# A change to a kernel

A Trainium2 kernel in raw Bass for eight cores. Each change is traced through the code before it is run; then its result is given, and at the end why.

## The inputs

From the reference program:

~~~python
kernel_name = 'mk_flamingo_gated_d1_seqx_r4_6cda47'
~~~

The reference program's inputs, by name, type and shape, before any split over the cores:

~~~text
x: float32 [16, 256, 512]
ctx_2048: float32 [16, 256, 512]
g_xattn: float32 [1]
g_ffn: float32 [1]
L0_xattn_time_decay: float32 [512]
L0_xattn_time_first: float32 [512]
L0_ffn_gate_w: float32 [8, 512]
L0_ffn_wd: float32 [8, 128, 512]
L0_ffn_bd: float32 [8, 128]
L0_ffn_wu: float32 [8, 512, 128]
L0_ffn_bu: float32 [8, 512]
L0_ffn_ws_d: float32 [128, 512]
L0_ffn_bs_d: float32 [128]
L0_ffn_ws_u: float32 [512, 128]
L0_ffn_bs_u: float32 [512]
~~~

## The kernel

This version passes the check below. Parts that the changes do not touch are left out, as marked.

~~~python
import numpy as np
import concourse.bass as bass
from concourse import mybir
from contextlib import ExitStack
B, T, C = 16, 256, 512
NE, BOT = 8, 128
P = 128
CORES = 8
ROWS = B * T // CORES
NT = ROWS // P
TILES_PER_SEQ = T // P
NC = C // P
NH = NE + 1
NG, PER_G = 3, 3
GROUP_H = PER_G * BOT
GROUP = [NE + GROUP_H, GROUP_H, GROUP_H]
GROUP_AT = [0, NC * GROUP[0], NC * (GROUP[0] + GROUP[1])]
WD_COLS = NC * sum(GROUP)
SLOT = P + 1
KB = 64
SPLIT_UP = 3
EPS = 1e-5
O_ID = 0
O_TD = O_ID + P
O_TF = O_TD + NC
O_GX = O_TF + NC
O_IOTA = O_GX + 2
N_SMALL = O_IOTA + NE
def build(nc, x, ctx, smalls, bias_up, bias_down, w_down, w_up, out):
    F32, F32R, U32 = mybir.dt.float32, mybir.dt.float32r, mybir.dt.uint32
    ACT = mybir.ActivationFunctionType
    ALU = mybir.AluOpType
    EXP_TANH, LN_EXP, GELU_TANH = "exp_and_others", "natural_log_exp_and_others", "gelu_and_others"
# ... lines 34 to 37 left out
    with stack:
        def sb(name, shape, dt=F32):
            return stack.enter_context(nc.sbuf_tensor(name, shape, dt))
        def ps(name, shape):
            return stack.enter_context(nc.psum_tensor(name, shape, F32))
        def sem(name):
            return stack.enter_context(nc.semaphore(name))
# ... lines 45 to 50 left out
        bu_raw = sb("bu_raw", [KB, C])
        bu = sb("bu", [P, C], F32R)
        bd_raw = sb("bd_raw", [NH, BOT])
        bd_hi, bd_lo = sb("bd_hi", [NH, BOT], F32R), sb("bd_lo", [NH, BOT], F32R)
        bd = sb("bd", [P, sum(GROUP)], F32R)
        pm = sb("pm", [P, P], F32R)
        sm = sb("sm", [P, N_SMALL])
# ... lines 58 to 66 left out
        act_h = sb("act_h", [P, NG, PER_G, BOT])
# ... lines 68 to 71 left out
        rate, decay = sb("rate", [P, NC]), sb("decay", [P, NC])
        s_old, s_new = sb("s_old", [P, NC]), sb("s_new", [P, NC])
        th2, tg = sb("th2", [P, 2]), sb("tg", [P, 2])
# ... lines 75 to 82 left out
        first, both = sb("first", [P, NT, NE]), sb("both", [P, NT, 2, NE])
        share = sb("share", [P, NT, NH])
# ... lines 85 to 94 left out
        def wd_pair(w, g, half):
            at, n = GROUP_AT[g] + 2 * half * GROUP[g], 2 * GROUP[g]
            return w[:, at:at + n]
# ... lines 98 to 100 left out
        HALVES, WHOLE = [(0, 2), (2, NC)], [(0, NC)]
        PARTS = [HALVES] + [WHOLE] * (NT - 1)
        CUTS = [HALVES] * NT
# ... lines 104 to 106 left out
        def parts_to(t, part=-1):
            return count_to(PARTS, t, part)
        def cuts_to(t, part=-1):
# ... lines 110 to 112 left out
        small_in, bu_in, bd_in = sem("small_in"), sem("bu_in"), sem("bd_in")
# ... lines 114 to 122 left out
        bu_zero, bu_hi_done, bu_done = sem("bu_zero"), sem("bu_hi_done"), sem("bu_done")
        bd_zero, bd_hi_done, bd_lo_done, bd_done = sem("bd_zero"), sem("bd_hi_done"), sem("bd_lo_done"), sem("bd_done")
        pm_done, comb_zero, parts_zero = sem("pm_done"), sem("comb_zero"), sem("parts_zero")
        u_split, tanh_done, tg_done = sem("u_split"), sem("tanh_done"), sem("tg_done")
        decay_step, scales_done, decay_row_done = sem("decay_step"), sem("scales_done"), sem("decay_row_done")
# ... lines 128 to 132 left out
        pv_done, pT_done = sem("pv_done"), sem("pT_done")
        sc_done, carry_done, scan_done, nd_done = sem("sc_done"), sem("carry_done"), sem("scan_done"), sem("nd_done")
        ln_done, r0_done, dr_done, r1_done = sem("ln_done"), sem("r0_done"), sem("dr_done"), sem("r1_done")
        y_done, yT_done, x1_done = sem("y_done"), sem("yT_done"), sem("x1_done")
        bn2_done, mv2_done, ve2_done = sem("bn2_done"), sem("mv2_done"), sem("ve2_done")
        rs2_done = sem("rs2_done")
        norm_done, normT_done = sem("norm_done"), sem("normT_done")
        n_hi_done, n_lo_done = sem("n_hi_done"), sem("n_lo_done")
        down_done, gate_step, th_done = sem("down_done"), sem("gate_step"), sem("th_done")
        parts_step, combT_sb = sem("parts_step"), sem("combT_sb")
        gelu_done, scale_done, hT_done = sem("gelu_done"), sem("scale_done"), sem("hT_done")
        h_out_done, h_lo_done = sem("h_out_done"), sem("h_lo_done")
        up_done, fin_done = sem("up_done"), sem("fin_done")
        GS = 8
        block = stack.enter_context(nc.Block())
        @block.sync
        def _(sp):
            def load_x(t):
                sp.dma_start(xs[:, t, :], x_d[t]).then_inc(x_in[t], 16)
            def load_ctx(t):
                sp.dma_start(cv[:, t, :], ctx_d[t]).then_inc(ctx_in[t], 16)
            def load_down(g):
                at = slice(GROUP_AT[g], GROUP_AT[g] + NC * GROUP[g])
                sp.dma_start(wd_raw[:, at], w_down[:, at]).then_inc(wd_in[g], 16)
            def load_up(g):
                at = slice(PER_G * g, PER_G * (g + 1))
                sp.dma_start(wu_raw[:, at, :].rearrange("p n c -> p (n c)"),
                             w_up[:, PER_G * g * C:PER_G * (g + 1) * C]).then_inc(wu_in[g], 16)
            load_x(0)
            sp.dma_start(sm[:, :], smalls).then_inc(small_in, 16)
            load_ctx(0)
            load_x(1)
            load_ctx(1)
            sp.dma_start(bd_raw[:, :], bias_down).then_inc(bd_in, 16)
            load_down(0)
            sp.dma_start(bu_raw[:, :], bias_up).then_inc(bu_in, 16)
            load_down(2)
            load_x(2)
            load_down(1)
            load_ctx(2)
            load_up(0)
            load_up(1)
            sp.wait_ge(down_done, NG)
            load_up(2)
            load_x(3)
            load_ctx(3)
            for t in range(NT):
                sp.wait_ge(fin_done, t + 1)
                sp.dma_start(out_d[t], xs[:, t, :]).then_inc(out_done[t], 16)
            for t in range(NT):
                sp.wait_ge(out_done[t], 16)
        @block.tensor
        def _(pe):
            def keep_warm(n):
                for _ in range(n):
                    nc.tensor.matmul(up_ps[:, 0:P], ident, ident, start=True, stop=True)
            def front_part(t, half, k):
                src = (cv, pk)[k]
                for c in (2 * half, 2 * half + 1):
                    last = nc.tensor.transpose(front_ps[:, c, k, :], src[:, t, c * P:(c + 1) * P], ident)
                return last
            def transpose_first():
                for half in range(2):
                    pe.wait_ge(p_done, half + 1)
                    front_part(0, half, 1)
                for half in range(2):
                    pe.wait_ge(pv_done, half + 1)
                    front_part(0, half, 0).then_inc(pT_done, 1)
            def transpose_front(t, half):
                pe.wait_ge(nd_done, NC * (t - 1) + 2 * half + 2)
                pe.wait_ge(pv_done, parts_to(t))
                front_part(t, half, 1)
                front_part(t, half, 0).then_inc(pT_done, 1)
            def transpose_y(t):
                if t >= 1:
                    pe.wait_ge(gelu_done, NG * (t - 1) + 2)
                for part, (a, b) in enumerate(CUTS[t]):
                    pe.wait_ge(y_done, cuts_to(t, part))
                    for c in range(a, b):
                        last = nc.tensor.transpose(down_ps[:, 1, c * P:(c + 1) * P], nd[:, t % 2, c, 0, 0:P], ident)
                last.then_inc(yT_done, 1)
            def transpose_normed(t):
                pe.wait_ge(norm_done, t + 1)
                if t >= 1:
                    pe.wait_ge(gelu_done, NG * (t - 1) + 3)
                for c in range(NC):
                    last = nc.tensor.transpose(down_ps[:, 2, c * P:(c + 1) * P], normed[:, c * P:(c + 1) * P], ident)
                last.then_inc(normT_done, 1)
            def add_bias(g):
                nc.tensor.matmul(down_ps[:, g, 0:GROUP[g]], pm[:, :], group_bias(g), start=False, stop=True) \
                    .then_inc(down_done, 1)
            def down_high(t, g):
                acc = down_ps[:, g, 0:GROUP[g]]
                if t >= 1:
                    pe.wait_ge(gelu_done, NG * (t - 1) + g + 1)
                if g == 0 and t >= 1:
                    pe.wait_ge(gate_step, GS * (t - 1) + 1)
                if g == 1:
                    pe.wait_ge(x1_done, t + 1)
                if g == 2:
                    pe.wait_ge(n_lo_done, t + 1)
                if t == 0:
                    pe.wait_ge(wd_hi_done[g], 2)
                for c in range(NC):
                    pe.wait_ge(n_hi_done, parts_to(t, c // 2 if len(PARTS[t]) > 1 else 0))
                    nc.tensor.matmul(acc, n_hi[:, c, :], wd_at(wd_hi, g, c), start=(c == 0), stop=False)
            def down_low(t, g):
                acc = down_ps[:, g, 0:GROUP[g]]
                pe.wait_ge(n_lo_done, t + 1)
                for c in range(NC):
                    nc.tensor.matmul(acc, n_lo[:, c, :], wd_at(wd_hi, g, c), start=False, stop=False)
                for c in range(NC):
                    if g == NG - 1 and c == NC // 2:
                        transpose_h(t, 0)
                    if t == 0 and g < NG - 1:
                        pe.wait_ge(wd_lo_done, NC * g + c + 1)
                    elif t == 0 and c == 0:
                        pe.wait_ge(wd_sum_done, 16)
                    nc.tensor.matmul(acc, n_hi[:, c, :], wd_at(wd_lo, g, c), start=False, stop=False)
                if t == 0 and g == 0:
                    pe.wait_ge(bd_done, 32)
                    pe.wait_ge(pm_done, 2)
                add_bias(g)
            def transpose_h(t, g):
                j = NG * t + g
                pe.wait_ge(scale_done, j + 1)
                if j >= 2:
                    pe.wait_ge(h_out_done, j - 1)
                    if (j - 2) // NG >= SPLIT_UP:
                        pe.wait_ge(h_lo_done, low_to((j - 2) // NG, (j - 2) % NG))
                for i in range(PER_G):
                    last = nc.tensor.transpose(hT_ps[:, j % 2, i * P:(i + 1) * P], act_h[:, g, i, :], ident)
                last.then_inc(hT_done, 1)
            def transpose_shares(t):
                pe.wait_ge(parts_step, 2 * t + 2)
                pe.wait_ge(h_out_done, NG * t + 1)
                if t >= SPLIT_UP:
                    pe.wait_ge(h_lo_done, low_to(t, 0))
                nc.tensor.transpose(hT_ps[0:KB, t % 2, GROUP_H:GROUP_H + P],
                                    parts[:, t, :, :].rearrange("p k e -> p (k e)").bitcast(F32),
                                    ident)
            def add_shares(t):
                pe.wait_ge(combT_sb, t + 1)
                if t == 0:
                    pe.wait_ge(bu_done, 1)
                nc.tensor.matmul(up_ps[:, :], combT[:, :], bu[:, :], start=False, stop=False)
            def up_plain(t, i):
                g = i // PER_G
                pe.wait_ge(h_out_done, NG * t + g + 1)
                if i == 0 and t >= 1:
                    pe.wait_ge(fin_done, t)
                if t == 0:
                    pe.wait_ge(wu_in[g], 16)
                if i == NH - 1:
                    add_shares(t)
                mm = nc.tensor.matmul(up_ps[:, :], h_all[:, i, :], wu_raw[:, i, :], start=(i == 0), stop=(i == NH - 1))
                if i % PER_G == PER_G - 1:
                    mm.then_inc(up_done, 1)
            def up(t, g):
                j = NG * t + g
                if g == 0:
                    pe.wait_ge(fin_done, t)
                pe.wait_ge(h_out_done, j + 1)
                at = range(PER_G * g, PER_G * (g + 1))
                if t == SPLIT_UP:
                    pe.wait_ge(wu_hi_done, PER_G * (g + 1))
                for i in at:
                    nc.tensor.matmul(up_ps[:, :], h_hi[:, i, :], wu_hi[:, i, :], start=(i == 0), stop=False)
                pe.wait_ge(h_lo_done, low_to(t, g))
                for i in at:
                    nc.tensor.matmul(up_ps[:, :], h_lo[:, i, :], wu_hi[:, i, :], start=False, stop=False)
                if g == NG - 1:
                    add_shares(t)
                if t == SPLIT_UP:
                    pe.wait_ge(wu_lo_done[g], 16)
                for i in at:
                    last = nc.tensor.matmul(up_ps[:, :], h_hi[:, i, :], wu_lo[:, i, :], start=False,
                                            stop=(i == NH - 1))
                last.then_inc(up_done, 1)
            pe.wait_ge(small_in, 16)
            keep_warm(4)
            transpose_first()
            keep_warm(26)
            transpose_y(0)
            keep_warm(13)
            transpose_normed(0)
            keep_warm(2)
            down_high(0, 0)
            down_high(0, 1)
            down_low(0, 0)
            transpose_front(1, 0)
            transpose_front(1, 1)
            down_low(0, 1)
            down_high(0, 2)
            down_low(0, 2)
            transpose_h(0, 1)
            for i in range(PER_G):
                up_plain(0, i)
            transpose_shares(0)
            transpose_h(0, 2)
            up_plain(0, 3)
            up_plain(0, 4)
            transpose_y(1)
            for i in range(5, 8):
                up_plain(0, i)
            transpose_normed(1)
            up_plain(0, 8)
            for t in range(1, NT):
                for g in range(NG):
                    if g == 1 and t + 1 < NT:
                        transpose_front(t + 1, 0)
                        transpose_front(t + 1, 1)
                    down_high(t, g)
                    down_low(t, g)
                transpose_h(t, 1)
                if t < SPLIT_UP:
                    for i in range(PER_G):
                        up_plain(t, i)
                    transpose_shares(t)
                    transpose_h(t, 2)
                    up_plain(t, 3)
                    up_plain(t, 4)
                    transpose_y(t + 1)
                    for i in range(5, 8):
                        up_plain(t, i)
                    transpose_normed(t + 1)
                    up_plain(t, 8)
                else:
                    up(t, 0)
                    transpose_shares(t)
                    transpose_h(t, 2)
                    if t + 1 < NT:
                        transpose_y(t + 1)
                    up(t, 1)
                    if t + 1 < NT:
                        transpose_normed(t + 1)
                    up(t, 2)
        @block.scalar
        def _(act):
            def exp_k(t):
                act.wait_ge(nm1_done, t + 1)
                for a, b in PARTS[t]:
                    nc.scalar.activation(pk[:, t, a * P:b * P], xs[:, t, a * P:b * P], ACT.Exp,
                                         bias=nm1[:, t:t + 1], scale=rs1[:, t:t + 1]).then_inc(p_done, 1)
            def decay_rows(half):
                at = slice(2 * half, 2 * half + 2)
                nc.scalar.activation(decay_row[:, at, :, 1:SLOT],
                                     decay[:, at].unsqueeze(2).unsqueeze(3).to_broadcast([P, 2, 2, P]),
                                     ACT.Copy).then_inc(decay_row_done, 1)
            def scan_copy(t, half):
                if t >= 2:
                    act.wait_ge(y_done, cuts_to(t - 2))
                    act.wait_ge(carry_done, t)
                act.wait_ge(pT_done, 2 * t + half + 1)
                for c in (2 * half, 2 * half + 1):
                    nc.scalar.activation(nd[:, t % 2, c, :, 1:SLOT], front_ps[:, c, :, :],
                                         ACT.Copy, scale=s_old[:, c:c + 1]).then_inc(sc_done, 1)
            def reciprocals(t, part):
                a, b = CUTS[t][part]
                act.wait_ge(nd_done, NC * t + b)
                if t >= 2:
                    act.wait_ge(y_done, cuts_to(t - 2))
                nc.scalar.activation(recip[:, t % 2, a:b, :], nd[:, t % 2, a:b, 1, 0:P], ACT.Ln).then_inc(ln_done, 1)
                act.wait_ge(ln_done, cuts_to(t, part))
                nc.scalar.activation(recip[:, t % 2, a:b, :], recip[:, t % 2, a:b, :], ACT.Exp,
                                     scale=-1.0).then_inc(r0_done, 1)
            def norm_hi(t):
                act.wait_ge(normT_done, t + 1)
                if t >= 1:
                    act.wait_ge(down_done, NG * t)
                for a, b in PARTS[t]:
                    nc.scalar.activation(n_hi[:, a:b, :].rearrange("p c n -> p (c n)"),
                                         down_ps[:, 2, a * P:b * P], ACT.Copy).then_inc(n_hi_done, 1)
            def gelu(t, g):
                j = NG * t + g
                act.wait_ge(down_done, j + 1)
                if t >= 1:
                    act.wait_ge(hT_done, j - NG + 1)
                if g == 0:
                    act.wait_ge(gate_step, GS * t + 1)
                at = GROUP[g] - GROUP_H
                nc.scalar.activation(act_h[:, g, :, :].rearrange("p i b -> p (i b)"), down_ps[:, g, at:at + GROUP_H],
                                     ACT.Gelu).then_inc(gelu_done, 1)
            def gate_tanh(t):
                act.wait_ge(gate_step, GS * t + 3)
                nc.scalar.activation(th[:, t:t + 1], gap[:, t:t + 1], ACT.Tanh, scale=-0.5).then_inc(th_done, 1)
            def h_out(t, g):
                j = NG * t + g
                act.wait_ge(hT_done, j + 1)
                to = h_all if t < SPLIT_UP else h_hi
                if t not in (0, SPLIT_UP):
                    act.wait_ge(up_done, j - NG + 1)
                nc.scalar.activation(to[:, PER_G * g:PER_G * (g + 1), :].rearrange("p i n -> p (i n)"),
                                     hT_ps[:, j % 2, 0:GROUP_H], ACT.Copy).then_inc(h_out_done, 1)
            def shares_copy(t):
                act.wait_ge(hT_done, NG * t + NG)
                if t >= 1:
                    act.wait_ge(up_done, NG * t)
                else:
                    act.wait_ge(comb_zero, 1)
                nc.scalar.activation(combT[0:KB, :], hT_ps[0:KB, t % 2, GROUP_H:GROUP_H + P],
                                     ACT.Copy).then_inc(combT_sb, 1)
            def down_high(g, half):
                act.wait_ge(wd_in[g], 16)
                nc.scalar.activation(wd_pair(wd_hi, g, half), wd_pair(wd_raw, g, half),
                                     ACT.Copy).then_inc(wd_hi_done[g], 1)
            def down_negate(g, half):
                nc.scalar.activation(wd_pair(wd_lo, g, half), wd_pair(wd_raw, g, half),
                                     ACT.Copy, scale=-1.0).then_inc(wd_neg_done, 1)
            def place_bias(k, half, ready):
                act.wait_ge(ready, 1)
                nc.scalar.dma_start(bd[k:k + 1, NE:].rearrange("o (n b) -> o n b", b=BOT).bitcast(F32),
                                    half[:, :].bitcast(F32)).then_inc(bd_done, 16)
            def up_high(i):
                act.wait_ge(wu_in[i // PER_G], 16)
                nc.scalar.activation(wu_hi[:, i, :], wu_raw[:, i, :], ACT.Copy).then_inc(wu_hi_done, 1)
            def up_negate(i):
                act.wait_ge(wu_in[i // PER_G], 16)
                nc.scalar.activation(wu_lo[:, i, :], wu_raw[:, i, :], ACT.Copy, scale=-1.0).then_inc(wu_neg_done, 1)
            nc.scalar.preload_act_table_set(EXP_TANH)
            act.wait_ge(small_in, 16)
            nc.scalar.activation(th2[:, :], sm[:, O_GX:O_GX + 2], ACT.Tanh).then_inc(tanh_done, 1)
            nc.scalar.preload_act_table_set(LN_EXP)
            exp_k(0)
            nc.scalar.activation(rate[:, :], sm[:, O_TD:O_TD + NC], ACT.Exp).then_inc(decay_step, 1)
            act.wait_ge(u_split, 2)
            nc.scalar.activation(s_old[:, :], s_old[:, :], ACT.Exp, scale=-1.0).then_inc(scales_done, 1)
            act.wait_ge(decay_step, 1)
            nc.scalar.activation(decay[:, :], rate[:, :], ACT.Exp, scale=-1.0).then_inc(decay_step, 1)
            nc.scalar.activation(s_new[:, :], s_new[:, :], ACT.Exp).then_inc(scales_done, 1)
            act.wait_ge(decay_step, 2)
            decay_rows(0)
            act.wait_ge(scales_done, 1)
            scan_copy(0, 0)
            scan_copy(0, 1)
            decay_rows(1)
            act.wait_ge(bd_in, 16)
            nc.scalar.activation(bd_hi[:, :], bd_raw[:, :], ACT.Copy).then_inc(bd_hi_done, 1)
            reciprocals(0, 0)
            down_high(0, 0)
            reciprocals(0, 1)
            down_high(0, 1)
            act.wait_ge(bd_zero, 1)
            place_bias(0, bd_hi, bd_hi_done)
            place_bias(1, bd_lo, bd_lo_done)
            act.wait_ge(bu_in, 16)
            act.wait_ge(bu_zero, 1)
            nc.scalar.activation(bu[0:KB, :], bu_raw[:, :], ACT.Copy).then_inc(bu_hi_done, 1)
            down_high(2, 0)
            down_negate(2, 0)
            down_high(2, 1)
            down_negate(2, 1)
            down_high(1, 0)
            norm_hi(0)
            down_high(1, 1)
            exp_k(1)
            nc.scalar.preload_act_table_set(GELU_TANH)
            scan_copy(1, 0)
            scan_copy(1, 1)
            gelu(0, 0)
            gate_tanh(0)
            gelu(0, 1)
            h_out(0, 0)
            gelu(0, 2)
            nc.scalar.preload_act_table_set(LN_EXP)
            h_out(0, 1)
            reciprocals(1, 0)
            reciprocals(1, 1)
            shares_copy(0)
            h_out(0, 2)
            exp_k(2)
            nc.scalar.preload_act_table_set(GELU_TANH)
            norm_hi(1)
            gelu(1, 0)
            gate_tanh(1)
            scan_copy(2, 0)
            scan_copy(2, 1)
            gelu(1, 1)
            h_out(1, 0)
            gelu(1, 2)
            nc.scalar.preload_act_table_set(LN_EXP)
            h_out(1, 1)
            reciprocals(2, 0)
            reciprocals(2, 1)
            up_high(0)
            shares_copy(1)
            h_out(1, 2)
            exp_k(3)
            nc.scalar.preload_act_table_set(GELU_TANH)
            up_negate(0)
            norm_hi(2)
            up_high(1)
            up_negate(1)
            up_high(2)
            gelu(2, 0)
            gate_tanh(2)
            scan_copy(3, 0)
            scan_copy(3, 1)
            up_negate(2)
            gelu(2, 1)
            h_out(2, 0)
            up_high(3)
            gelu(2, 2)
            nc.scalar.preload_act_table_set(LN_EXP)
            h_out(2, 1)
            reciprocals(3, 0)
            reciprocals(3, 1)
            up_negate(3)
            shares_copy(2)
            h_out(2, 2)
            nc.scalar.preload_act_table_set(GELU_TANH)
            up_high(4)
            up_negate(4)
            up_high(5)
            up_negate(5)
            for i in range(6, NH):
                up_high(i)
            norm_hi(3)
            for i in range(6, NH):
                up_negate(i)
            gelu(3, 0)
            gate_tanh(3)
            gelu(3, 1)
            h_out(3, 0)
# ... lines 557 to 561 left out
        def _(dve):
            V = nc.vector
            def measure1(t):
                dve.wait_ge(x_in[t], 16)
                V.bn_stats(bn1[:, t, :], xs[:, t, :]).then_inc(bn1_done, 1)
            def merge1(t):
                dve.wait_ge(bn1_done, t + 1)
                V.bn_aggr(mv1[:, t, :], bn1[:, t, :]).then_inc(mv1_done, 1)
                dve.wait_ge(mv1_done, t + 1)
                V.tensor_scalar(ve1[:, t:t + 1], mv1[:, t, 1:2], EPS, None, ALU.add).then_inc(ve1_done, 1)
            def shift1(t):
                dve.wait_ge(rs1_done, t + 1)
                V.scalar_tensor_tensor(nm1[:, t:t + 1], mv1[:, t, 0:1], -1.0, rs1[:, t:t + 1], ALU.mult,
                                       ALU.mult).then_inc(nm1_done, 1)
            def weigh_ctx(t):
                dve.wait_ge(ctx_in[t], 16)
                for part, (a, b) in enumerate(PARTS[t]):
                    at = slice(a * P, b * P)
                    dve.wait_ge(p_done, parts_to(t, part))
                    V.tensor_tensor(cv[:, t, at], cv[:, t, at], pk[:, t, at], ALU.mult).then_inc(pv_done, 1)
            def carry(t):
                before = nd[:, t % 2, :, :, 0:1]
                if t >= 2:
                    dve.wait_ge(y_done, cuts_to(t - 2))
                if t % TILES_PER_SEQ == 0:
                    V.memset(before, 0.0).then_inc(carry_done, 1)
                else:
                    dve.wait_ge(scan_done, 2 * t)
                    V.tensor_copy(before, nd[:, (t - 1) % 2, :, :, P:SLOT]).then_inc(carry_done, 1)
            def scan(t, half):
                at = slice(2 * half, 2 * half + 2)
                dve.wait_ge(sc_done, NC * t + 2 * half + 2)
                dve.wait_ge(carry_done, t + 1)
                if t == 0:
                    dve.wait_ge(row_zero, 1)
                    dve.wait_ge(decay_row_done, half + 1)
                row = nd[:, t % 2, at, :, :].rearrange("p c k s -> p (c k s)")
                V.tensor_tensor_scan(row, decay_row[:, at, :, :].rearrange("p c k s -> p (c k s)"), row, 0.0,
                                     ALU.mult, ALU.add).then_inc(scan_done, 1)
            def present(t, half):
                dve.wait_ge(scan_done, 2 * t + half + 1)
                if t == 0:
                    dve.wait_ge(scales_done, 2)
                for c in (2 * half, 2 * half + 1):
                    V.scalar_tensor_tensor(nd[:, t % 2, c, :, 0:P], front_ps[:, c, :, :],
                                           s_new[:, c:c + 1], nd[:, t % 2, c, :, 0:P], ALU.mult,
                                           ALU.add).then_inc(nd_done, 1)
            def quotient(t, part):
                a, b = CUTS[t][part]
                r = recip[:, t % 2, a:b, :]
                num, den = nd[:, t % 2, a:b, 0, 0:P], nd[:, t % 2, a:b, 1, 0:P]
                dve.wait_ge(r0_done, cuts_to(t, part))
                V.tensor_tensor(den, den, r, ALU.mult).then_inc(dr_done, 1)
                dve.wait_ge(dr_done, cuts_to(t, part))
                V.scalar_tensor_tensor(r, den, 2.0, r, ALU.subtract, ALU.mult).then_inc(r1_done, 1)
                dve.wait_ge(r1_done, cuts_to(t, part))
                V.tensor_tensor(num, num, r, ALU.mult).then_inc(y_done, 1)
            def residual(t):
                dve.wait_ge(yT_done, t + 1)
                if t == 0:
                    dve.wait_ge(tg_done, 2)
                V.scalar_tensor_tensor(xs[:, t, :], down_ps[:, 1, :], tg[:, 0:1], xs[:, t, :], ALU.mult,
                                       ALU.add).then_inc(x1_done, 1)
            def stats2(t):
                dve.wait_ge(x1_done, t + 1)
                V.bn_stats(bn2[:, t, :], xs[:, t, :]).then_inc(bn2_done, 1)
                dve.wait_ge(bn2_done, t + 1)
                V.bn_aggr(mv2[:, t, :], bn2[:, t, :]).then_inc(mv2_done, 1)
                dve.wait_ge(mv2_done, t + 1)
                V.tensor_scalar(ve2[:, t:t + 1], mv2[:, t, 1:2], EPS, None, ALU.add).then_inc(ve2_done, 1)
            def norm(t):
                dve.wait_ge(rs2_done, t + 1)
                if t >= 1:
                    dve.wait_ge(normT_done, t)
                V.tensor_scalar(normed[:, :], xs[:, t, :], mv2[:, t, 0:1], rs2[:, t:t + 1], ALU.subtract,
                                ALU.mult).then_inc(norm_done, 1)
            def norm_lo(t):
                dve.wait_ge(n_hi_done, parts_to(t))
                if t >= 1:
                    dve.wait_ge(down_done, NG * t)
                V.tensor_tensor(n_lo[:, :, :].rearrange("p c n -> p (c n)"), down_ps[:, 2, :],
                                n_hi[:, :, :].rearrange("p c n -> p (c n)").bitcast(F32),
                                ALU.subtract).then_inc(n_lo_done, 1)
# ... lines 645 to 660 left out
            def shares(t):
                dve.wait_ge(th_done, t + 1)
                dve.wait_ge(gate_step, GS * t + 7)
                V.scalar_tensor_tensor(share[:, t, 1:NH], both[:, t, 1, :], th[:, t:t + 1], both[:, t, 0, :], ALU.mult,
                                       ALU.add).then_inc(gate_step, 1)
            def down_low(g, c):
                dve.wait_ge(wd_hi_done[g], c // 2 + 1)
                V.tensor_tensor(wd_at(wd_lo, g, c), wd_at(wd_raw, g, c), wd_at(wd_hi, g, c).bitcast(F32),
                                ALU.subtract).then_inc(wd_lo_done, 1)
            def scale(t, g):
                j = NG * t + g
                dve.wait_ge(gelu_done, j + 1)
                if g == 0:
                    dve.wait_ge(gate_step, GS * t + GS)
                    if t == 0:
                        dve.wait_ge(share0_done, 1)
                V.tensor_tensor(act_h[:, g, :, :], act_h[:, g, :, :],
                                share[:, t, PER_G * g:PER_G * (g + 1)].unsqueeze(2).to_broadcast([P, PER_G, BOT]),
                                ALU.mult).then_inc(scale_done, 1)
            def h_low(t, g):
                j = NG * t + g
                at = slice(PER_G * g, PER_G * (g + 1))
                dve.wait_ge(h_out_done, j + 1)
                V.tensor_tensor(h_lo[:, at, :].rearrange("p i n -> p (i n)"), hT_ps[:, j % 2, 0:GROUP_H],
                                h_hi[:, at, :].rearrange("p i n -> p (i n)").bitcast(F32),
                                ALU.subtract).then_inc(h_lo_done, 1)
            def finish(t):
                dve.wait_ge(up_done, NG * t + NG)
                V.scalar_tensor_tensor(xs[:, t, :], up_ps[:, :], tg[:, 1:2], xs[:, t, :], ALU.mult,
                                       ALU.add).then_inc(fin_done, 1)
            V.memset(bd[:, :].bitcast(F32), 0.0).then_inc(bd_zero, 1)
            V.memset(combT[:, :].bitcast(F32), 0.0).then_inc(comb_zero, 1)
            V.memset(bu[:, :].bitcast(F32), 0.0).then_inc(bu_zero, 1)
            carry(0)
            measure1(0)
            merge1(0)
            dve.wait_ge(small_in, 16)
            V.tensor_scalar(s_old[:, :], sm[:, O_TF:O_TF + NC], 0.0, None, ALU.max).then_inc(u_split, 1)
            V.tensor_scalar(s_new[:, :], sm[:, O_TF:O_TF + NC], 0.0, None, ALU.min).then_inc(u_split, 1)
            shift1(0)
            dve.wait_ge(tanh_done, 1)
            for k, f in enumerate((-1.0, 0.5)):
                V.tensor_scalar(tg[:, k:k + 1], th2[:, k:k + 1], f, None, ALU.mult).then_inc(tg_done, 1)
            weigh_ctx(0)
            scan(0, 0)
            present(0, 0)
            scan(0, 1)
            present(0, 1)
            quotient(0, 0)
            quotient(0, 1)
            measure1(1)
            residual(0)
            stats2(0)
            merge1(1)
            norm(0)
            shift1(1)
            down_low(0, 0)
            down_low(0, 1)
            norm_lo(0)
            down_low(0, 2)
            down_low(0, 3)
            weigh_ctx(1)
            for c in range(NC):
                down_low(1, c)
            routing(0)
            shares(0)
            scale(0, 0)
            carry(1)
            scan(1, 0)
            present(1, 0)
            scale(0, 1)
            scan(1, 1)
            present(1, 1)
            scale(0, 2)
            quotient(1, 0)
            quotient(1, 1)
            measure1(2)
            residual(1)
            stats2(1)
            merge1(2)
            norm(1)
            shift1(2)
            norm_lo(1)
            weigh_ctx(2)
            finish(0)
            routing(1)
            shares(1)
            scale(1, 0)
            carry(2)
            scan(2, 0)
            present(2, 0)
            scale(1, 1)
            scan(2, 1)
            present(2, 1)
            scale(1, 2)
            measure1(3)
            quotient(2, 0)
            merge1(3)
            quotient(2, 1)
            shift1(3)
            residual(2)
            stats2(2)
            norm(2)
            weigh_ctx(3)
            norm_lo(2)
            finish(1)
            routing(2)
            shares(2)
            scale(2, 0)
            carry(3)
            scan(3, 0)
            present(3, 0)
            scale(2, 1)
            scan(3, 1)
            present(3, 1)
            scale(2, 2)
            quotient(3, 0)
            quotient(3, 1)
            residual(3)
            stats2(3)
# ... lines 781 to 793 left out
        def _(pool):
            Q = nc.gpsimd
            def rstd1(t):
                pool.wait_ge(ve1_done, t + 1)
                Q.tensor_tensor(rs1[:, t:t + 1], ve1[:, t:t + 1], mhalf[:, :], ALU.pow).then_inc(rs1_done, 1)
            def rstd2(t):
                pool.wait_ge(ve2_done, t + 1)
                Q.tensor_tensor(rs2[:, t:t + 1], ve2[:, t:t + 1], mhalf[:, :], ALU.pow).then_inc(rs2_done, 1)
            def share_parts(t):
                pool.wait_ge(gate_step, GS * t + GS)
                high = parts[:, t, :, 0:NH]
                Q.tensor_copy(high, share[:, t, :].unsqueeze(1).to_broadcast([P, 2, NH])).then_inc(parts_step, 1)
                pool.wait_ge(parts_step, 2 * t + 1)
                Q.tensor_tensor(parts[:, t, 0, NH:2 * NH], share[:, t, :], parts[:, t, 0, 0:NH].bitcast(F32),
                                ALU.subtract).then_inc(parts_step, 1)
            def up_residue(g):
                at = slice(PER_G * g, PER_G * (g + 1))
                raw, lo = (w[:, at, :].rearrange("p n c -> p (n c)") for w in (wu_raw, wu_lo))
                pool.wait_ge(wu_hi_done, PER_G * (g + 1))
                pool.wait_ge(wu_neg_done, PER_G * (g + 1))
                Q.dma_start(lo, raw, accum_op=ALU.add).then_inc(wu_lo_done[g], 16)
            Q.memset(mhalf[:, :], -0.5).then_inc(mhalf_done, 1)
            Q.memset(decay_row[:, :, :, 0:1], 0.0).then_inc(row_zero, 1)
            Q.memset(pm[:, :].bitcast(F32), 0.0).then_inc(pm_done, 1)
            Q.memset(parts[:, :, :, :].bitcast(F32), 0.0).then_inc(parts_zero, 1)
            Q.memset(share[:, :, 0], 2.0).then_inc(share0_done, 1)
            pool.wait_ge(pm_done, 1)
            Q.memset(pm[0:2, :].bitcast(F32), 1.0).then_inc(pm_done, 1)
            pool.wait_ge(mhalf_done, 1)
            rstd1(0)
            pool.wait_ge(bd_hi_done, 1)
            Q.tensor_tensor(bd_lo[:, :], bd_raw[:, :], bd_hi[:, :].bitcast(F32), ALU.subtract).then_inc(bd_lo_done, 1)
            pool.wait_ge(bu_hi_done, 1)
            pool.wait_ge(y_done, cuts_to(0))
            Q.tensor_tensor(bu[KB // 2:KB, :], bu_raw[KB // 2:KB, :], bu[KB // 2:KB, :].bitcast(F32),
                            ALU.subtract).then_inc(bu_done, 1)
            pool.wait_ge(bu_done, 1)
            rstd2(0)
            rstd1(1)
            pool.wait_ge(wd_neg_done, 2)
            at = slice(GROUP_AT[NG - 1], GROUP_AT[NG - 1] + NC * GROUP[NG - 1])
            Q.dma_start(wd_lo[:, at], wd_raw[:, at], accum_op=ALU.add).then_inc(wd_sum_done, 16)
            pool.wait_ge(parts_zero, 1)
            pool.wait_ge(share0_done, 1)
            share_parts(0)
            rstd2(1)
            rstd1(2)
            share_parts(1)
            rstd1(3)
            rstd2(2)
            share_parts(2)
            up_residue(0)
            rstd2(3)
            up_residue(1)
            up_residue(2)
            share_parts(3)
def kernel(x, ctx_2048, g_xattn, g_ffn, L0_xattn_time_decay, L0_xattn_time_first, L0_ffn_gate_w, L0_ffn_wd,
# ... lines 851 to 857 left out
    at = np.cumsum([0] + GROUP)
# ... lines 859 to 861 left out
    smalls = np.zeros((P, N_SMALL), np.float32)
# ... lines 863 to 877 left out
    aps = [nc.dram_tensor(name, v.shape, mybir.dt.from_np(v.dtype), kind="ExternalInput").ap()
           for name, v in per_core[0].items()]
    out = nc.dram_tensor("out", (ROWS, C), mybir.dt.float32, kind="ExternalOutput").ap()
# ... lines 881 to 884 left out
~~~

## The check

Each version is built for the chip and then run in the instruction-level simulator with its race detector on. The run must end, and the outputs must be finite and agree with the reference within bounds. A version can fail by a data race, a semaphore race, a deadlock, NaN or inf, wrong values, a read of memory that it has not written, or a refusal by the build. The simulator fills memory that was never written with NaN and refuses most reads of bytes that still belong to an earlier tile.

## Change 1, to the kernel above

~~~diff
--- before.py
+++ after.py
@@ -19,6 +19,7 @@
 SLOT = P + 1
 KB = 64
 SPLIT_UP = 3
+Y_AFTER, NORM_AFTER = [6, 5, 5], [9, 8, 8]
 EPS = 1e-5
 O_ID = 0
 O_TD = O_ID + P
@@ -140,7 +141,8 @@
         n_hi_done, n_lo_done = sem("n_hi_done"), sem("n_lo_done")
         down_done, gate_step, th_done = sem("down_done"), sem("gate_step"), sem("th_done")
         parts_step, combT_sb = sem("parts_step"), sem("combT_sb")
-        gelu_done, scale_done, hT_done = sem("gelu_done"), sem("scale_done"), sem("hT_done")
+        gelu_done, hT_done = sem("gelu_done"), sem("hT_done")
+        scale_done, scale_act_done = sem("scale_done"), sem("scale_act_done")
         h_out_done, h_lo_done = sem("h_out_done"), sem("h_lo_done")
         up_done, fin_done = sem("up_done"), sem("fin_done")
         GS = 8
@@ -159,16 +161,15 @@
                 sp.dma_start(wu_raw[:, at, :].rearrange("p n c -> p (n c)"),
                              w_up[:, PER_G * g * C:PER_G * (g + 1) * C]).then_inc(wu_in[g], 16)
             load_x(0)
-            sp.dma_start(sm[:, :], smalls).then_inc(small_in, 16)
             load_ctx(0)
             load_x(1)
             load_ctx(1)
             sp.dma_start(bd_raw[:, :], bias_down).then_inc(bd_in, 16)
             load_down(0)
+            load_x(2)
+            load_down(2)
+            load_down(1)
             sp.dma_start(bu_raw[:, :], bias_up).then_inc(bu_in, 16)
-            load_down(2)
-            load_x(2)
-            load_down(1)
             load_ctx(2)
             load_up(0)
             load_up(1)
@@ -195,14 +196,14 @@
                 for half in range(2):
                     pe.wait_ge(p_done, half + 1)
                     front_part(0, half, 1)
-                for half in range(2):
                     pe.wait_ge(pv_done, half + 1)
                     front_part(0, half, 0).then_inc(pT_done, 1)
-            def transpose_front(t, half):
-                pe.wait_ge(nd_done, NC * (t - 1) + 2 * half + 2)
+            def transpose_front(t):
                 pe.wait_ge(pv_done, parts_to(t))
-                front_part(t, half, 1)
-                front_part(t, half, 0).then_inc(pT_done, 1)
+                for half in range(2):
+                    pe.wait_ge(nd_done, NC * (t - 1) + 2 * half + 2)
+                    front_part(t, half, 1)
+                    front_part(t, half, 0).then_inc(pT_done, 1)
             def transpose_y(t):
                 if t >= 1:
                     pe.wait_ge(gelu_done, NG * (t - 1) + 2)
@@ -255,7 +256,10 @@
                 add_bias(g)
             def transpose_h(t, g):
                 j = NG * t + g
-                pe.wait_ge(scale_done, j + 1)
+                if (t, g) == (0, 1):
+                    pe.wait_ge(scale_act_done, 1)
+                else:
+                    pe.wait_ge(scale_done, j + 1 if j < 1 else j)
                 if j >= 2:
                     pe.wait_ge(h_out_done, j - 1)
                     if (j - 2) // NG >= SPLIT_UP:
@@ -310,7 +314,7 @@
                                             stop=(i == NH - 1))
                 last.then_inc(up_done, 1)
             pe.wait_ge(small_in, 16)
-            keep_warm(4)
+            keep_warm(8)
             transpose_first()
             keep_warm(26)
             transpose_y(0)
@@ -320,52 +324,38 @@
             down_high(0, 0)
             down_high(0, 1)
             down_low(0, 0)
-            transpose_front(1, 0)
-            transpose_front(1, 1)
+            transpose_front(1)
             down_low(0, 1)
             down_high(0, 2)
             down_low(0, 2)
             transpose_h(0, 1)
-            for i in range(PER_G):
-                up_plain(0, i)
-            transpose_shares(0)
-            transpose_h(0, 2)
-            up_plain(0, 3)
-            up_plain(0, 4)
-            transpose_y(1)
-            for i in range(5, 8):
-                up_plain(0, i)
-            transpose_normed(1)
-            up_plain(0, 8)
-            for t in range(1, NT):
-                for g in range(NG):
-                    if g == 1 and t + 1 < NT:
-                        transpose_front(t + 1, 0)
-                        transpose_front(t + 1, 1)
-                    down_high(t, g)
-                    down_low(t, g)
-                transpose_h(t, 1)
+            for t in range(NT):
+                if t >= 1:
+                    for g in range(NG):
+                        down_high(t, g)
+                        down_low(t, g)
+                    transpose_h(t, 1)
                 if t < SPLIT_UP:
                     for i in range(PER_G):
                         up_plain(t, i)
                     transpose_shares(t)
                     transpose_h(t, 2)
-                    up_plain(t, 3)
-                    up_plain(t, 4)
+                    for i in range(3, Y_AFTER[t]):
+                        up_plain(t, i)
                     transpose_y(t + 1)
-                    for i in range(5, 8):
+                    up_plain(t, Y_AFTER[t])
+                    if t + 2 < NT:
+                        transpose_front(t + 2)
+                    for i in range(Y_AFTER[t] + 1, NORM_AFTER[t]):
                         up_plain(t, i)
                     transpose_normed(t + 1)
-                    up_plain(t, 8)
+                    for i in range(NORM_AFTER[t], NH):
+                        up_plain(t, i)
                 else:
                     up(t, 0)
                     transpose_shares(t)
                     transpose_h(t, 2)
-                    if t + 1 < NT:
-                        transpose_y(t + 1)
                     up(t, 1)
-                    if t + 1 < NT:
-                        transpose_normed(t + 1)
                     up(t, 2)
         @block.scalar
         def _(act):
@@ -439,26 +429,32 @@
             def down_negate(g, half):
                 nc.scalar.activation(wd_pair(wd_lo, g, half), wd_pair(wd_raw, g, half),
                                      ACT.Copy, scale=-1.0).then_inc(wd_neg_done, 1)
-            def place_bias(k, half, ready):
-                act.wait_ge(ready, 1)
-                nc.scalar.dma_start(bd[k:k + 1, NE:].rearrange("o (n b) -> o n b", b=BOT).bitcast(F32),
-                                    half[:, :].bitcast(F32)).then_inc(bd_done, 16)
+            def scale_h(t, g):
+                j = NG * t + g
+                act.wait_ge(gelu_done, j + 1)
+                act.wait_ge(gate_step, GS * t + GS)
+                for i in range(PER_G):
+                    e = PER_G * g + i
+                    last = nc.scalar.activation(act_h[:, g, i, :], act_h[:, g, i, :], ACT.Copy,
+                                                scale=share[:, t, e:e + 1])
+                last.then_inc(scale_act_done, 1)
             def up_high(i):
                 act.wait_ge(wu_in[i // PER_G], 16)
                 nc.scalar.activation(wu_hi[:, i, :], wu_raw[:, i, :], ACT.Copy).then_inc(wu_hi_done, 1)
             def up_negate(i):
                 act.wait_ge(wu_in[i // PER_G], 16)
                 nc.scalar.activation(wu_lo[:, i, :], wu_raw[:, i, :], ACT.Copy, scale=-1.0).then_inc(wu_neg_done, 1)
+            nc.scalar.dma_start(sm[:, :], smalls).then_inc(small_in, 16)
             nc.scalar.preload_act_table_set(EXP_TANH)
             act.wait_ge(small_in, 16)
             nc.scalar.activation(th2[:, :], sm[:, O_GX:O_GX + 2], ACT.Tanh).then_inc(tanh_done, 1)
             nc.scalar.preload_act_table_set(LN_EXP)
+            nc.scalar.activation(rate[:, :], sm[:, O_TD:O_TD + NC], ACT.Exp).then_inc(decay_step, 1)
+            act.wait_ge(decay_step, 1)
+            nc.scalar.activation(decay[:, :], rate[:, :], ACT.Exp, scale=-1.0).then_inc(decay_step, 1)
             exp_k(0)
-            nc.scalar.activation(rate[:, :], sm[:, O_TD:O_TD + NC], ACT.Exp).then_inc(decay_step, 1)
             act.wait_ge(u_split, 2)
             nc.scalar.activation(s_old[:, :], s_old[:, :], ACT.Exp, scale=-1.0).then_inc(scales_done, 1)
-            act.wait_ge(decay_step, 1)
-            nc.scalar.activation(decay[:, :], rate[:, :], ACT.Exp, scale=-1.0).then_inc(decay_step, 1)
             nc.scalar.activation(s_new[:, :], s_new[:, :], ACT.Exp).then_inc(scales_done, 1)
             act.wait_ge(decay_step, 2)
             decay_rows(0)
@@ -472,12 +468,6 @@
             down_high(0, 0)
             reciprocals(0, 1)
             down_high(0, 1)
-            act.wait_ge(bd_zero, 1)
-            place_bias(0, bd_hi, bd_hi_done)
-            place_bias(1, bd_lo, bd_lo_done)
-            act.wait_ge(bu_in, 16)
-            act.wait_ge(bu_zero, 1)
-            nc.scalar.activation(bu[0:KB, :], bu_raw[:, :], ACT.Copy).then_inc(bu_hi_done, 1)
             down_high(2, 0)
             down_negate(2, 0)
             down_high(2, 1)
@@ -487,67 +477,71 @@
             down_high(1, 1)
             exp_k(1)
             nc.scalar.preload_act_table_set(GELU_TANH)
+            act.wait_ge(bu_in, 16)
+            act.wait_ge(bu_zero, 1)
+            nc.scalar.activation(bu[0:KB, :], bu_raw[:, :], ACT.Copy).then_inc(bu_hi_done, 1)
             scan_copy(1, 0)
             scan_copy(1, 1)
             gelu(0, 0)
             gate_tanh(0)
             gelu(0, 1)
+            scale_h(0, 1)
             h_out(0, 0)
             gelu(0, 2)
             nc.scalar.preload_act_table_set(LN_EXP)
             h_out(0, 1)
             reciprocals(1, 0)
             reciprocals(1, 1)
+            exp_k(2)
+            nc.scalar.preload_act_table_set(GELU_TANH)
             shares_copy(0)
             h_out(0, 2)
-            exp_k(2)
-            nc.scalar.preload_act_table_set(GELU_TANH)
+            scan_copy(2, 0)
+            scan_copy(2, 1)
             norm_hi(1)
             gelu(1, 0)
             gate_tanh(1)
-            scan_copy(2, 0)
-            scan_copy(2, 1)
             gelu(1, 1)
+            up_high(0)
             h_out(1, 0)
             gelu(1, 2)
             nc.scalar.preload_act_table_set(LN_EXP)
             h_out(1, 1)
             reciprocals(2, 0)
             reciprocals(2, 1)
-            up_high(0)
+            exp_k(3)
+            nc.scalar.preload_act_table_set(GELU_TANH)
             shares_copy(1)
             h_out(1, 2)
-            exp_k(3)
-            nc.scalar.preload_act_table_set(GELU_TANH)
             up_negate(0)
+            scan_copy(3, 0)
+            scan_copy(3, 1)
             norm_hi(2)
             up_high(1)
             up_negate(1)
             up_high(2)
             gelu(2, 0)
             gate_tanh(2)
-            scan_copy(3, 0)
-            scan_copy(3, 1)
             up_negate(2)
             gelu(2, 1)
+            up_high(3)
             h_out(2, 0)
-            up_high(3)
             gelu(2, 2)
             nc.scalar.preload_act_table_set(LN_EXP)
             h_out(2, 1)
             reciprocals(3, 0)
             reciprocals(3, 1)
+            nc.scalar.preload_act_table_set(GELU_TANH)
             up_negate(3)
             shares_copy(2)
             h_out(2, 2)
-            nc.scalar.preload_act_table_set(GELU_TANH)
             up_high(4)
             up_negate(4)
             up_high(5)
             up_negate(5)
+            norm_hi(3)
             for i in range(6, NH):
                 up_high(i)
-            norm_hi(3)
             for i in range(6, NH):
                 up_negate(i)
             gelu(3, 0)
@@ -698,28 +692,30 @@
             V.tensor_scalar(s_old[:, :], sm[:, O_TF:O_TF + NC], 0.0, None, ALU.max).then_inc(u_split, 1)
             V.tensor_scalar(s_new[:, :], sm[:, O_TF:O_TF + NC], 0.0, None, ALU.min).then_inc(u_split, 1)
             shift1(0)
-            dve.wait_ge(tanh_done, 1)
-            for k, f in enumerate((-1.0, 0.5)):
-                V.tensor_scalar(tg[:, k:k + 1], th2[:, k:k + 1], f, None, ALU.mult).then_inc(tg_done, 1)
             weigh_ctx(0)
+            measure1(1)
             scan(0, 0)
             present(0, 0)
             scan(0, 1)
             present(0, 1)
+            dve.wait_ge(tanh_done, 1)
+            for k, f in enumerate((-1.0, 0.5)):
+                V.tensor_scalar(tg[:, k:k + 1], th2[:, k:k + 1], f, None, ALU.mult).then_inc(tg_done, 1)
             quotient(0, 0)
             quotient(0, 1)
-            measure1(1)
+            measure1(2)
             residual(0)
             stats2(0)
             merge1(1)
+            merge1(2)
             norm(0)
             shift1(1)
             down_low(0, 0)
             down_low(0, 1)
             norm_lo(0)
+            weigh_ctx(1)
             down_low(0, 2)
             down_low(0, 3)
-            weigh_ctx(1)
             for c in range(NC):
                 down_low(1, c)
             routing(0)
@@ -728,50 +724,47 @@
             carry(1)
             scan(1, 0)
             present(1, 0)
-            scale(0, 1)
+            shift1(2)
             scan(1, 1)
             present(1, 1)
             scale(0, 2)
             quotient(1, 0)
             quotient(1, 1)
-            measure1(2)
+            weigh_ctx(2)
             residual(1)
             stats2(1)
-            merge1(2)
             norm(1)
-            shift1(2)
+            carry(2)
+            scan(2, 0)
             norm_lo(1)
-            weigh_ctx(2)
-            finish(0)
+            present(2, 0)
+            measure1(3)
+            merge1(3)
             routing(1)
             shares(1)
             scale(1, 0)
-            carry(2)
-            scan(2, 0)
-            present(2, 0)
+            finish(0)
+            scan(2, 1)
             scale(1, 1)
-            scan(2, 1)
             present(2, 1)
+            shift1(3)
             scale(1, 2)
-            measure1(3)
             quotient(2, 0)
-            merge1(3)
             quotient(2, 1)
-            shift1(3)
+            weigh_ctx(3)
             residual(2)
             stats2(2)
             norm(2)
-            weigh_ctx(3)
+            carry(3)
+            scan(3, 0)
             norm_lo(2)
-            finish(1)
+            present(3, 0)
             routing(2)
             shares(2)
             scale(2, 0)
-            carry(3)
-            scan(3, 0)
-            present(3, 0)
+            finish(1)
+            scan(3, 1)
             scale(2, 1)
-            scan(3, 1)
             present(3, 1)
             scale(2, 2)
             quotient(3, 0)
@@ -799,6 +792,10 @@
             def rstd2(t):
                 pool.wait_ge(ve2_done, t + 1)
                 Q.tensor_tensor(rs2[:, t:t + 1], ve2[:, t:t + 1], mhalf[:, :], ALU.pow).then_inc(rs2_done, 1)
+            def place_bias(k, half, ready):
+                pool.wait_ge(ready, 1)
+                Q.dma_start(bd[k:k + 1, NE:].rearrange("o (n b) -> o n b", b=BOT).bitcast(F32),
+                            half[:, :].bitcast(F32)).then_inc(bd_done, 16)
             def share_parts(t):
                 pool.wait_ge(gate_step, GS * t + GS)
                 high = parts[:, t, :, 0:NH]
@@ -823,23 +820,27 @@
             rstd1(0)
             pool.wait_ge(bd_hi_done, 1)
             Q.tensor_tensor(bd_lo[:, :], bd_raw[:, :], bd_hi[:, :].bitcast(F32), ALU.subtract).then_inc(bd_lo_done, 1)
-            pool.wait_ge(bu_hi_done, 1)
-            pool.wait_ge(y_done, cuts_to(0))
-            Q.tensor_tensor(bu[KB // 2:KB, :], bu_raw[KB // 2:KB, :], bu[KB // 2:KB, :].bitcast(F32),
-                            ALU.subtract).then_inc(bu_done, 1)
-            pool.wait_ge(bu_done, 1)
+            pool.wait_ge(bd_zero, 1)
+            place_bias(0, bd_hi, bd_hi_done)
+            place_bias(1, bd_lo, bd_lo_done)
             rstd2(0)
             rstd1(1)
+            rstd1(2)
             pool.wait_ge(wd_neg_done, 2)
             at = slice(GROUP_AT[NG - 1], GROUP_AT[NG - 1] + NC * GROUP[NG - 1])
             Q.dma_start(wd_lo[:, at], wd_raw[:, at], accum_op=ALU.add).then_inc(wd_sum_done, 16)
             pool.wait_ge(parts_zero, 1)
             pool.wait_ge(share0_done, 1)
             share_parts(0)
+            pool.wait_ge(bu_hi_done, 1)
+            pool.wait_ge(parts_step, 2)
+            pool.wait_ge(pv_done, parts_to(2))
+            Q.tensor_tensor(bu[KB // 2:KB, :], bu_raw[KB // 2:KB, :], bu[KB // 2:KB, :].bitcast(F32),
+                            ALU.subtract).then_inc(bu_done, 1)
+            pool.wait_ge(bu_done, 1)
             rstd2(1)
-            rstd1(2)
+            rstd1(3)
             share_parts(1)
-            rstd1(3)
             rstd2(2)
             share_parts(2)
             up_residue(0)
~~~

### Trace

1. The diff in order.
- Constants `Y_AFTER`, `NORM_AFTER`: PE loop bounds.
- New semaphore `scale_act_done`.
- SP: the `smalls` load leaves for the ACT queue; `bu_raw` and `wd` groups are reordered.
- PE: `transpose_first` and `transpose_front` interleave halves (`front_ps`); `transpose_h` has a new wait; `keep_warm(8)`; t=0 joins the loop; fronts move to tile t+2.
- ACT: `place_bias` removed, `scale_h` added (`act_h`, `share`); `rate`/`decay`, `bu`, `exp_k`, `scan_copy`, `norm_hi`, `up_high` move.
- DVE: `tg`, `measure1`, `merge1`, `shift1`, `weigh_ctx`, `carry`, `scan`, `present`, `finish` move; `scale(0, 1)` is gone.
- Pool: gets `place_bias`; the `bu` residue moves behind `share_parts(0)`; `rstd1(2)` and `rstd1(3)` move earlier.

2. `scale_done` numbering. DVE now runs scale(0,0), (0,2), (1,0), (1,1), (1,2), (2,0), giving 1, 2, 3, 4, 5, 6. The wait is `scale_done, j + 1 if j < 1 else j`: j=0 needs 1, j=2 needs 2, j=3 needs 3, j=6 needs 6. Each count lands exactly on its own scale. j=1 uses `scale_act_done`. The tile 3 calls are in left-out DVE lines.

3. `scale_h(0, 1)`. It waits `gelu_done` 2 (its producer, same engine) and `gate_step` 8, which `shares(0)` raises after writing `share[:, t, 1:NH]`; elements 3 to 5 lie in that range. `scale=share[...]` is a [P,1] pointer, as in `scan_copy`. Could PE read the first two experts early, since only `last` increments? The ACT queue is strict FIFO by the Trainium skill, and the increment fires at completion of the third instruction. The skill does not spell out completion order of three ACT writes, so a small doubt stays. The overwrite by `gelu(1, 1)` waits `hT_done` 2, after transpose_h(0,1).

4. Can `scale_h` block a producer of `gate_step` 8? `gate_tanh(0)` stands before it on ACT. DVE reaches `routing(0)` after `down_low(1, c)`, which needs `wd_hi_done[1]` 2, from ACT instructions earlier still. `routing` is partly left out; its order is unchanged. No cycle is visible.

5. The small inputs. ACT issues the DMA, then waits `small_in` 16; DVE and PE wait it too. `decay` waits `decay_step` 1, after `rate`. All these Exps run under LN_EXP. `residual(0)` still waits `tg_done` 2, and `tanh_done` precedes those writes.

6. `front_ps`. Each half of [P, 4, 2, 128] fp32 takes 2 KiB, one bank if the tensor starts on a bank boundary. `transpose_first` now writes pk then cv of half 0 behind `p_done` 1 and `pv_done` 1, then half 1 behind 2 and 2. ACT reads half 0 while PE writes half 1: different banks. In `transpose_front(2)`, `nd_done` 6 guards half 0 and 8 guards half 1; `present(1)` produces these after `scan(1)`, which follows `sc_done`, so both readers are done.

7. The PE loop. t=0: up 0-2, shares, h, up 3-5, y(1), up 6, front(2), up 7-8, normed(1). t=1: up 3-4, y(2), up 5, front(3), up 6-7, normed(2), up 8. t=2: up 3-4, y(3), up 5, up 6-7, normed(3), up 8. All nine experts appear once, and `down_ps` bank guards in `transpose_y` and `transpose_normed` are untouched. The tile 3 branch loses only dead code.

8. Deadlock around tile 0. DVE `weigh_ctx(1)` now precedes `down_low(0, 2)`. It needs `exp_k(1)` on ACT, which needs `norm_hi(0)` (transpose_normed(0), earlier on PE) and `shift1(1)` (earlier on DVE). PE `down_low(0, 0)` then gets `wd_lo_done` 4. ACT's wait on `bu_in` rests on an unconditional SP load. The chain closes.

9. Tile 1 front work. `weigh_ctx(2)` needs `exp_k(2)`, whose `nm1_done` 3 comes from `shift1(2)`; that needs Pool `rstd1(2)`, which stands before the `wd_neg_done` wait and needs only `merge1(2)`. `exp_k(2)` follows `reciprocals(1)`, which need `nd_done` 8 from `present(1, 1)`. `front(2)` follows y(1); up 6 needs `h_out(0, 2)`, which ACT issues before `scan_copy(2)`. DVE runs `norm(1)` before `scan(2, 0)`, and ACT runs `scan_copy(2)` before `norm_hi(1)`; PE does front(2) before normed(1). The three orders agree.

10. The `bu` residue. Pool waits `bu_hi_done`, `parts_step` 2 and `pv_done, parts_to(2)`. PE needs `bu_done` only in `add_shares(0)`, at up 8. `weigh_ctx(2)` does not depend on up 8, and `rstd2(1)` follows on Pool before `norm(1)` needs it. `bu_raw` has landed because ACT waited `bu_in` before `bu_hi_done`.

11. Tile 2 on DVE. `finish(0)` moves behind `scale(1, 0)`; PE waits `fin_done` 1 only at up_plain(1,0), after transpose_h(1,1), which needs scale(1,1). DVE order scale(1,0), finish(0), scan(2,1), scale(1,1) never waits on up_plain(1,0): `finish(0)` needs `up_done` 3, already issued. `shift1(3)` needs `rstd1(3)`, which Pool runs after `rstd2(1)` and before `share_parts(1)`; `merge1(3)` precedes `routing(1)`. `x_in[3]` needs only `down_done` 3. `exp_k(3)` then frees `weigh_ctx(3)` and front(3), ahead of normed(2).

12. `nd` reuse. Does `carry(2)` overwrite column 0 of slot 0 while PE transposes y(0)? `residual(0)` waited `yT_done` 1 earlier on DVE. `scan_copy(2)` waits `carry_done` 2, so `carry(1)` has read column P, and `pT_done` 5, behind y(0) on PE. For tile 3, `residual(1)` precedes `carry(3)`, which waits `scan_done` 6; front(3) follows y(1). Nothing is left unordered.

13. `place_bias` on Pool. It waits `bd_zero`, `bd_hi_done` and `bd_lo_done`. Both sides are bitcast F32, so no cast. Both DMAs share `bd_done`, but the only printed wait is for the full 32. `rstd2(0)` comes after and needs nothing from PE bias.

14. Tables and weights. `scale_h`, `shares_copy`, `h_out` and `up_high` use Copy, present in every set; `exp_k(2)` and `exp_k(3)` stand before the GELU preload. `up_high` keeps order 0 to 8 and `up_negate` too, so counts 3, 6, 9 still name the groups. `norm_hi(3)` moving up only needs `normT_done` 4, whose chain through `rstd2(3)` needs residue 0, i.e. `up_high`/`up_negate` 0 to 2, issued before.

15. Weighing. The riskiest new access is the ACT scaling of `act_h[:, 1]` with one increment on the third write, closed by `pe.wait_ge(scale_act_done, 1)` and the FIFO queue. Semaphore numbering, slot reuse and cross-engine order all hold in the printed lines. The forecast is that the version will pass, with remaining doubt on that single increment and unprinted lines.

Verdict before the run: it passes the check (chance of passing: 85 in 100).

### Result

The version passed the check. It also gave the right result on a Trainium2 chip.

## Why change 1 passed

A near version failed with a data race:

~~~text
RaceCondition: Serialization hazard (Pool instruction with Q7 core 2 reading SBUF partitions 32-47 then Pool instruction with Q7 core 0 reading SBUF partitions 32-47): the earlier instruction is Pool instruction #21 and engine Pool is only synchronized with Pool instructions through #20 when the current instruction issues; two Q7 cores both reading, or both writing, the same 16 SBUF partitions at the same time can corrupt data and hang the Pool engine (seen on trn2 hardware). Make the Pool engine wait for the earlier instruction's completion before it issues the current one.
Earlier instruction:
[cut]
~~~

From that version to this one:

~~~diff
--- before.py
+++ after.py
@@ -834,7 +834,9 @@
             share_parts(0)
             pool.wait_ge(bu_hi_done, 1)
-            pool.wait_ge(nd_done, NC + NC)
+            pool.wait_ge(parts_step, 2)
+            pool.wait_ge(pv_done, parts_to(2))
             Q.tensor_tensor(bu[KB // 2:KB, :], bu_raw[KB // 2:KB, :], bu[KB // 2:KB, :].bitcast(F32),
                             ALU.subtract).then_inc(bu_done, 1)
+            pool.wait_ge(bu_done, 1)
             rstd2(1)
             rstd1(3)
~~~

The fragile place is Pool, where the residue subtraction on `bu[KB // 2:KB, :]` now stands between `share_parts(0)` and `rstd2(1)`. That operand starts at partition 32. As the message's core 0 on partitions 32-47 shows, Q7 cores are counted from the operand's start partition, so core 0 works on partitions 32-47 here, while in the full-height neighbours core 2 does. Two Pool instructions in which different cores read, or write, the same partitions therefore need a completion wait between them.

Before it, `pool.wait_ge(parts_step, 2)` waits for the last instruction of `share_parts(0)`, which reads `share` and `parts` over all partitions. After it, `pool.wait_ge(bu_done, 1)` holds `rstd2(1)`, which starts at partition 0.

The near version had `pool.wait_ge(nd_done, NC + NC)` in place of the `parts_step` and `pv_done` waits, and lacked the wait on `bu_done`. Its message reports an instruction with core 2 reading partitions 32-47, then one with core 0 reading the same, with Pool synchronized only through #20 while the earlier one is #21. The lines shown do not name the pair, but the residue is the only printed Pool compute instruction whose operands start at partition 32, so it is the later one. The earlier one, just past the wait on `parts_step` 1, is the second instruction of `share_parts(0)`. The wait on `bu_done` closes the same hazard on the other side, which this message does not report. `nd_done` is raised by DVE and, by the message, did not order that completion. The rule comes from the message.

The trace in hindsight. The forecast was right, but no step decided the real risk. Step 10 quoted "Pool waits `bu_hi_done`, `parts_step` 2" and checked only deadlock and data arrival; it never asked which Q7 cores share partitions 32-47, nor used the `bu_done` wait on Pool. Step 6 says of `nd_done` 6 and 8 "`present(1)` produces these"; they are for `transpose_front(2)`, where NC + 2 = 6 and NC + 4 = 8, so that holds. Step 15's "riskiest new access" is not the one the near run broke on. The pass closes the doubt in step 3 about one increment for three ACT writes, for this check. Steps 2, 4 and 14 touch left-out DVE, `routing` or ACT lines. Step 1 is wrong that the `wd` groups are reordered: they still load as 0, 2, 1, and it is `load_x(2)` and `bu_raw` that move around them. Step 4 calls `routing` partly left out, but its whole body is unprinted. Step 14 says that `norm_hi(3)` needs only `normT_done` 4, but it also waits for `down_done` 9, which PE raises before `transpose_normed(3)`.

To carry over. When a Pool compute instruction whose operand starts at a partition other than 0 is moved among full-height Pool instructions, check for a wait on Pool's own preceding instruction before it and on its own completion after it.
